# A change to a kernel

A Trainium2 kernel in raw Bass. Each change is traced through the code before it is run; then its result is given, and at the end why.

## The inputs

From the reference program:

~~~python
kernel_name = 'mk_xattn_ffn_d1_seqx_r4_49a15b'
~~~

The reference program's inputs, by name, type and shape:

~~~text
x: float32 [8, 256, 1024]
ctx_4096: float32 [8, 256, 1024]
mask_BxSxS2_ff0: float32 [8, 256, 256]
L0_xattn_wq: float32 [1024, 4096]
L0_xattn_wk: float32 [1024, 1024]
L0_xattn_wv: float32 [1024, 1024]
L0_xattn_wo: float32 [4096, 1024]
L0_ffn_qweight: int32 [8, 1024, 32]
L0_ffn_lut4: float32 [1024, 16]
L0_ffn_lut8: float32 [1024, 256]
L0_ffn_bias: float32 [1024]
~~~

## The kernel

This version passes the check below. Parts that the changes do not touch are left out, as marked.

~~~python
class Steps:
    def __init__(self, eng, sem, base):
        self.eng, self.sem, self.base, self.n = eng, sem, base, 0
    def mark(self, instruction):
        instruction.then_inc(self.sem, 1)
        self.n += 1
    def wait(self):
        self.eng.wait_ge(self.sem, self.base + self.n)
def build_xattn_ffn(nc, x, ctx, mask, wq, wk, wv, wo, qweight, lut4, bias, rope_cos, rope_sin, out):
    from contextlib import ExitStack
    from concourse import mybir
    F32, F32R, I32 = mybir.dt.float32, mybir.dt.float32r, mybir.dt.int32
    ALU, ACT = mybir.AluOpType, mybir.ActivationFunctionType
    P = 128
    NB, S, D = x.shape
    DK = P
    HQ, HKV = wq.shape[1] // DK, wk.shape[1] // DK
    REP = HQ // HKV
    C = D // P
    TS = S // P
    NH = 2
    HB = NB // NH
    HT = HB * TS
    UNITS = HB * REP
# ... lines 25 to 28 left out
    NN = D // BANK
# ... lines 30 to 33 left out
    assert (S, DK, TS, NN, REP, HB, C) == (256, 128, 2, 2, 4, 4, 8)
    A_ROPES = NB * HKV
    HALF_UNITS = HKV * UNITS
    A_WIDE = 1 + NB * TS * NN
    BURST = TS * NN
    HALF_WIDE = HKV * HB * BURST + HT * NN
# ... lines 40 to 47 left out
    K_TURNS = {V1: 4, D0: 5, V3: 6}
# ... lines 49 to 51 left out
    AHEAD, LAG = 2, 3
# ... lines 53 to 57 left out
    for hf in range(NH):
# ... lines 59 to 61 left out
            if hf + 1 < NH and t - 1 >= LN_LAG:
                LN_ORDER.append((hf + 1, 1, t - 1 - LN_LAG))
        if hf + 1 < NH:
            LN_ORDER += [(hf + 1, 1, t) for t in SIDE[hf + 1].values()]
    LN = {key: e for e, key in enumerate(LN_ORDER)}
    LN_SIDE = [(hf, 1, t) for hf in range(NH) for t in SIDE[hf].values()]
    LN_BANKS = {(0, 1, 0): (0, 1), (0, 1, 1): (2, 5), (0, 1, 2): (6, 7), (0, 1, 3): (1, 4), (0, 1, 4): (6, 7)}
    for key in LN_ORDER:
        if key not in LN_SIDE and key not in LN_BANKS:
            LN_BANKS[key] = ((2, 5), (0, 3))[len(LN_BANKS) % 2]
    LN_SPLIT = {key: n + 1 for n, key in enumerate(LN_BANKS)}
    LN_FREE = {key: max([0] + [n for other, n in LN_SPLIT.items() if n < LN_SPLIT[key]
                               and set(LN_BANKS[other]) & set(LN_BANKS[key])]) for key in LN_BANKS}
    x_tiles = x.rearrange("b (t p) d -> (b t) p d", p=P)
    out_tiles = out.rearrange("b (t p) d -> (b t) p d", p=P)
    ctx_tiles = ctx.rearrange("b (t p) d -> b t p d", p=P)
    mask_v = mask.rearrange("b (t p) k -> b p t k", p=P)
    wk_v = wk.rearrange("(c p) n -> c p n", p=P)
    wv_v = wv.rearrange("(c p) n -> c p n", p=P)
    wq_v = wq.rearrange("(c p) (h n) -> h p c n", p=P, n=DK)
    wo_v = wo.rearrange("(h p) n -> h p n", p=DK)
    qw_v = qweight[0:BITS].rearrange("k (t p) w -> t p k w", p=P)
    lut_v = lut4.rearrange("(t p) l -> t p l", p=P)
    bias_v = bias.rearrange("(a n) -> a n", a=1)
    k_scr = nc.dram_tensor("k_scratch", (HKV, NB, P, 2 * S), F32, kind="Internal").ap()
    v_scr = nc.dram_tensor("v_scratch", (NB, TS, 2, P, HKV * DK), F32, kind="Internal").ap()
    w_scr = nc.dram_tensor("w_scratch", (P, 2, C, D), F32, kind="Internal").ap()
    with ExitStack() as stack:
        def sb(name, shape, dt):
            return stack.enter_context(nc.sbuf_tensor(name, shape, dt))
        def sem(name):
            return stack.enter_context(nc.semaphore(name))
        W = sb("weights_split", [P, 2 * C * D], F32R)
        X = sb("acts_split", [P, 2 * C * D], F32R)
        R = sb("small_split", [P, 6144], F32R)
        wk_s = W[:, :].rearrange("p (c l n) -> p c l n", c=C, l=2)
        wv_s = X[:, :].rearrange("p (c l n) -> p c l n", c=C, l=2)
        ctxT = R[:, 0:4096].rearrange("p (c l n) -> p c l n", c=C, l=2)
        k_stage = R[:, 4096:5120].rearrange("p (s l n) -> p s l n", s=2, l=2)
        k_stage_all, v_stage_all = R[:, 4096:5120], R[:, 5120:6144]
        wq_s = W[:, 0:8192].rearrange("p (h c l n) -> p h c l n", h=REP, c=C, l=2)
        wo_s = W[:, 8192:16384].rearrange("p (h l n) -> p h l n", h=REP, l=2)
        xT = X[:, :].rearrange("p (c l n) -> p c l n", c=C, l=2)
        q_s = R[:, 0:2048].rearrange("p (s l n) -> p s l n", s=4, l=2)
        o_s = R[:, 2048:3072].rearrange("p (s l n) -> p s l n", s=2, l=2)
        k_s = R[:, 4096:4608].rearrange("p (l n) -> p l n", l=2)
        v_s = R[:, 4608:5120].rearrange("p (k l n) -> p k l n", k=TS, l=2)
        pT_s = R[:, 5120:6144].rearrange("p (l k n) -> p l k n", l=2, k=TS)
        w4_s = W[:, :].rearrange("p (c l n) -> p c l n", c=C, l=2)
        acc_t = sb("residual", [P, HT * D], F32)
        acc = acc_t[:, :].rearrange("p (t n) -> p t n", t=HT)
        ctx_stage = acc_t[:, 0:2048].rearrange("p (t n) -> p t n", t=TS)
        codes = acc_t[:, 2048:3072].bitcast(I32)
        term_v = acc_t[:, 3072:4096]
        sum_v = acc_t[:, 4096:5120]
        sum_p = acc_t[:, 6144:7168]
        planes = acc_t[:, 7168:7296].bitcast(I32).rearrange("p (k w) -> p k w", k=BITS)
        spread = acc_t[:, 7296:7808].bitcast(I32).rearrange("p (r k w) -> p r k w", r=4, k=BITS)
        nibbles = acc_t[:, 7808:7936].bitcast(I32).rearrange("p (r w) -> p r w", r=4)
        lut_t = acc_t[:, 7936:7936 + LEVELS]
        raw_t = sb("raw", [P, 2 * D], F32)
        raw = raw_t[:, :].rearrange("p (s n) -> p s n", s=2)
        a_raw = [raw[:, 0, :], raw[:, 1, :]] + [acc_t[:, i * D:(i + 1) * D] for i in range(2, A_SLOTS)]
        ln_row = sb("ln_row", [P, D], F32)
        term_p = [acc_t[:, 5120:6144], ln_row[:, :]]
        prob_t = sb("probs", [P, 2 * TS * S], F32)
        probs = prob_t[:, :].rearrange("p (s t k) -> p s t k", s=2, t=TS)
        bias_t = prob_t[:, :]
        mask_t = sb("mask_tile", [P, TS, S], F32)
        rope_x = sb("rope_x", [P, S], F32)
        rope_a = sb("rope_a", [P, S], F32)
        rope_b = sb("rope_b", [P, S], F32)
        ropes = [(rope_x[:, :], rope_a[:, :], rope_b[:, :]), tuple(prob_t[:, i * S:(i + 1) * S] for i in range(3))]
        cos_t = sb("cos_t", [P, S], F32)
        sin_t = sb("sin_t", [P, S], F32)
        ident = sb("ident", [P, P], F32)
        stat_t = sb("row_numbers", [P, 56], F32)
        neg_max, row_max, row_sum, row_inv = (
            stat_t[:, i * 2 * TS:(i + 1) * 2 * TS].rearrange("p (s t) -> p s t", s=2) for i in range(4))
        ln_stat = stat_t[:, 16:40].rearrange("p (s n k) -> p s n k", s=2, n=2)
        ln_mv = stat_t[:, 40:44].rearrange("p (s k) -> p s k", s=2)
        ln_ve, ln_sd, ln_y, ln_e, ln_f, ln_r = (stat_t[:, 44 + 2 * i:46 + 2 * i] for i in range(6))
        bank = [stack.enter_context(nc.psum_tensor(f"bank{i}", [P, BANK], F32)) for i in range(8)]
        ctx_ps = [bank[i] for i in (0, 1, 2, 5)]
        w4_ps = [bank[3], bank[4]]
        k_ps = [bank[3][:, 0:S], bank[4][:, 0:S]]
        q_ps = bank[3][:, 0:S]
        wide_ps = [bank[6], bank[7]]
        out_ps = [bank[1], bank[4], bank[6], bank[7]]
        s_ps = bank[0]
        pT_ps = bank[2]
# ... lines 153 to 160 left out
        k_in, v_in, mask_in = sem("k_in"), sem("v_in"), sem("mask_in")
        w4_in = [sem(f"w4_in{c}") for c in range(C)]
        bias_in = sem("bias_in")
        k_stored = [sem(f"k_stored{s}") for s in range(2)]
# ... lines 165 to 170 left out
        stage_hi, stage_lo = sem("stage_hi"), sem("stage_lo")
        dq_step = sem("dq_step")
        term_ready, term_used = sem("term_ready"), sem("term_used")
        w4_ready, w4_tr = sem("w4_ready"), sem("w4_tr")
        rope_mm, rope_in = sem("rope_mm"), sem("rope_in")
        rope_cosd, rope_sind = sem("rope_cosd"), sem("rope_sind")
        rope_sum, rope_hi, rope_lo = sem("rope_sum"), sem("rope_hi"), sem("rope_lo")
        wide_mm, wide_free = sem("wide_mm"), sem("wide_free")
        s_mm, s_read, s_max = sem("s_mm"), sem("s_read"), sem("s_max")
        exp_done, inv_ready, inv_max = sem("exp_done"), sem("inv_ready"), sem("inv_max")
        p_ready, pT_tr, pT_hi, pT_lo = sem("p_ready"), sem("pT_tr"), sem("pT_hi"), sem("pT_lo")
        o_mm, o_hi, o_lo = sem("o_mm"), sem("o_hi"), sem("o_lo")
        ln_step, ln_var, ln_std = sem("ln_step"), sem("ln_var"), sem("ln_std")
        side_tr, side_hi, side_lo = sem("side_tr"), sem("side_hi"), sem("side_lo")
        ln_rows, ln_tr, ln_hi, ln_lo = sem("ln_rows"), sem("ln_tr"), sem("ln_hi"), sem("ln_lo")
        biased, out_ready, w4_used = sem("biased"), sem("out_ready"), sem("w4_used")
        held = sem("held")
        def beside(hf, u):
            for j in range(2):
                if u - j in SIDE[hf]:
                    return (hf, 1, SIDE[hf][u - j]), j
        def staging(i):
            return (k_stage_all, k_stored[0]) if i in K_TURNS else (v_stage_all, v_stored)
        def hold(eng):
            eng.sem_inc(held, 1)
        block = stack.enter_context(nc.Block())
        @block.sync
        def _(sp):
            def load_piece(src, stage, arrived):
                if len(src.shape) == 3:
                    stage = stage.rearrange("p (c n) -> p c n", c=C)
                sp.dma_start(stage, src).then_inc(arrived, 16)
            def load_raw(k, src, slot):
                sp.wait_ge(w_lo, A_LOW + k - 1)
                load_piece(src, raw[:, slot, :], raw_in[slot])
            for t in range(TS):
                sp.dma_start(ctx_stage[:, t, :], ctx_tiles[0, t]).then_inc(ctx_in[t], 16)
            for k in range(A_PIECES):
                if A_SLOTS <= k < A_SLOTS + C:
                    sp.wait_ge(w_lo, k - A_SLOTS + 1)
                elif k >= A_SLOTS + C:
                    sp.wait_ge(wv_lo, k - A_SLOTS - C + 1)
                load_piece((wk_v, wv_v)[k // C][k % C], a_raw[k % A_SLOTS], a_raw_in[k % A_SLOTS])
                if k == C - 1:
                    sp.dma_start(cos_t[:, :], rope_cos).then_inc(tables_in, 16)
# ... lines 216 to 221 stand in the diff
                    for t in range(TS):
                        sp.dma_start(acc[:, t, :], x_tiles[t]).then_inc(x_in[t], 16)
                    for h in range(2):
                        load_raw(h, wq_v[h], h)
                else:
                    sp.wait_ge(ctx_tr, 4 * b + 4)
                    hold(sp)
                    for t in range(TS):
                        sp.dma_start(ctx_stage[:, t, :], ctx_tiles[b + 1, t]).then_inc(ctx_in[t], 16)
                for g in range(HKV):
                    sp.wait_ge(rope_lo, 2 + b * HKV + g + 1)
                    sp.dma_start(k_scr[g, b], k_stage[:, g % 2].bitcast(F32)
                                 .rearrange("p l n -> p (l n)")).then_inc(k_stored[g % 2], 16)
                if not last:
                    sp.dma_start(planes, qw_v[b + 1]).then_inc(planes_in, 16)
                def store_values(i, t, n):
                    sp.wait_ge(stage_lo, STAGED // 2 + b * STAGED + i + 1)
                    stage, stored = staging(i)
                    sp.dma_start(v_scr[b, t, :, :, n * BANK:(n + 1) * BANK].rearrange("l p n -> p l n"),
                                 stage.bitcast(F32).rearrange("p (l n) -> p l n", l=2)).then_inc(stored, 16)
                def store_weights(i, j):
                    sp.wait_ge(stage_lo, STAGED // 2 + b * STAGED + i + 1)
                    stage, stored = staging(i)
                    dst = w_scr.rearrange("p j k (t n) -> t j p k n", n=P)
                    sp.dma_start(dst[b, j], stage.bitcast(F32).rearrange("p (k n) -> p k n", n=P)
                                 ).then_inc(stored, 16)
                def load_rows(tiles):
                    for t in tiles:
                        sp.dma_start(acc[:, t, :], x_tiles[t]).then_inc(x_in[t], 16)
                store_values(V0, 0, 0)
                store_values(V1, 0, 1)
                store_values(V2, 1, 0)
                store_weights(D0, 0)
                if not last:
                    sp.dma_start(lut_t, lut_v[b + 1]).then_inc(lut_in, 16)
                else:
                    sp.wait_ge(w4_tr, 2 * NB)
                    load_rows((2, 3))
# ... lines 260 to 265 stand in the diff
                if last:
                    load_rows(range(5, HT))
            with sp.Fori(0, NB - 1) as b:
                batch(b)
            batch(NB - 1, last=True)
            sp.wait_ge(k_stored[0], 16 + 16 * NB * (HKV // 2 + len(K_TURNS)))
            sp.wait_ge(k_stored[1], 16 + 16 * NB * (HKV // 2))
# ... lines 273 to 279 stand in the diff
                        n = n0 + b * REP
                        def load_values():
                            sp.wait_ge(o_mm, n + 1)
                            hold(sp)
# ... lines 284 to 296 stand in the diff
                                    load_values()
                                load_raw(piece + REP + g * 2 * REP + h, wo_v[g * REP + h], h % 2)
                        if b == 1:
                            load_raw(piece + REP + g * 2 * REP + REP - 1, wo_v[g * REP + REP - 1], (REP - 1) % 2)
                        if b in (1, 2):
                            load_values()
                        if b >= 2 and not last:
                            for h in (2 * b - 4, 2 * b - 3):
# ... lines 305 to 313 stand in the diff
                        sp.wait_ge(rope_mm, A_ROPES + units)
                    elif c == REP:
                        sp.wait_ge(o_mm, 1 + units - 1)
                    elif c == REP + 1:
                        sp.wait_ge(o_mm, 1 + units)
                    elif c == REP + 2:
                        sp.wait_ge(wide_mm, A_WIDE + hf * HALF_WIDE + HKV * HB * BURST)
                    hold(sp)
                    w4_src = w_scr.rearrange("p j (l c) n -> j c p l n", l=2)
                    sp.dma_start(w4_s[:, c].bitcast(F32), w4_src[c // 4, c % 4]).then_inc(w4_in[c], 16)
                    if c == REP + 1:
                        sp.wait_ge(pT_tr, 2 + units)
                        sp.dma_start(bias_t, bias_v.to_broadcast([P, D])).then_inc(bias_in, 16)
                if hf + 1 < NH:
                    for h in range(2):
                        load_raw(piece + HALF_PIECES + h, wq_v[h], h)
                for t in range(HT):
                    sp.wait_ge(out_ready, hf * HT + t + 1)
                    sp.dma_start(out_tiles[hf * HT + t], acc[:, t, :]).then_inc(out_stored, 16)
                    if hf + 1 < NH:
                        sp.wait_ge(out_stored, 16 * (hf * HT + t + 1))
                        sp.dma_start(acc[:, t, :], x_tiles[(hf + 1) * HT + t]).then_inc(x_in[t], 16)
                        if t == HT - 2:
                            for h in range(2, REP):
                                load_raw(piece + HALF_PIECES + h, wq_v[h], h % 2)
            for hf in range(NH):
                half(hf)
            sp.wait_ge(out_stored, 16 * NH * HT)
        @block.tensor
        def _(pe):
            pe.sem_inc(s_mm, 1)
            pe.sem_inc(o_mm, 1)
            pe.sem_inc(pT_tr, 2)
            pe.sem_inc(wide_mm, 1)
            pe.wait_ge(ident_ok, 1)
            def turn_context(loaded):
                for t in range(TS):
                    pe.wait_ge(ctx_in[t], loaded)
                    for c in range(C):
                        col = (c % 2) * S + t * P
                        last = pe.transpose(ctx_ps[c // 2][:, col:col + P],
                                            ctx_stage[:, t, c * P:(c + 1) * P], ident[:, :])
# ... lines 356 to 366 left out
            def batch(b, last=False):
# ... lines 368 to 380 left out
                def values(t, n, split):
# ... lines 382 to 391 left out
                    done.then_inc(wide_mm, 1)
# ... lines 393 to 409 left out
            with pe.Fori(0, NB - 1) as b:
                batch(b)
            batch(NB - 1, last=True)
            def half(hf):
                piece = A_LOW + hf * HALF_PIECES
                wide0 = A_WIDE + hf * HALF_WIDE
                def query(r, wanted, u, first):
                    b, h = u // REP % HB, u % REP
                    if b == 0:
                        pe.wait_ge(w_lo, wanted)
                    if first and h == 0:
# ... lines 421 to 432 left out
                r_half = A_ROPES + hf * HALF_UNITS
# ... lines 434 to 441 left out
                def step(g, units, first=False, last=False):
                    n0 = hf * HALF_UNITS + g * UNITS
                    w0 = wide0 + g * HB * BURST
                    r0 = r_half + g * UNITS
                    def scores(u):
                        if u % REP == 0:
                            pe.wait_ge(k_in, 16 * (hf * HKV * HB + g * HB + u // REP + 1))
                        pe.wait_ge(rope_lo, 2 + r0 + u + 1)
                        pe.wait_ge(s_read, n0 + u + 1)
                        for t in range(TS):
                            for i, (a, m) in enumerate(PASSES):
                                last = pe.matmul(s_ps[:, t * S:(t + 1) * S],
                                                 q_s[:, u % 4, a, t * P:(t + 1) * P], k_s[:, m, :],
                                                 start=i == 0, stop=i == 2)
                        last.then_inc(s_mm, 1)
# ... lines 457 to 471 left out
                    def attend(u):
                        if u % REP == 0:
                            pe.wait_ge(v_in, 16 * (hf * HKV * HB + g * HB + u // REP + 1))
                        pe.wait_ge(pT_lo, 1 + n0 + u + 1)
                        pe.wait_ge(o_lo, n0 + u + 1)
                        for k in range(TS):
                            for i, (a, m) in enumerate(PASSES):
                                last = pe.matmul(o_ps, v_s[:, k, a, :], pT_s[:, m, k, :],
                                                 start=k == 0 and i == 0, stop=k == TS - 1 and i == 2)
                        last.then_inc(o_mm, 1)
                    def project(u):
                        b, h = u // REP, u % REP
                        if b == 0:
                            pe.wait_ge(w_lo, piece + REP + g * 2 * REP + h + 1)
                        if first and hf == 0 and u == 0:
                            pe.wait_ge(ln_lo, LN_SPLIT[0, 1, 4])
                        pe.wait_ge(o_lo, 1 + n0 + u + 1)
                        for part in range(BURST):
                            t, n = part // NN, part % NN
                            if h == 0:
                                pe.wait_ge(wide_free, w0 - A_WIDE + b * BURST + part + 1)
                            for i, (a, m) in enumerate(PASSES):
                                last = pe.matmul(out_ps[part][:, :], o_s[:, u % 2, a, t * P:(t + 1) * P],
                                                 wo_s[:, h, m, n * BANK:(n + 1) * BANK],
                                                 start=h == 0 and i == 0, stop=h == REP - 1 and i == 2)
                            if h == REP - 1:
                                last.then_inc(wide_mm, 1)
                    for u in units:
                        if not last or u < UNITS:
                            scores(u)
                        side = beside(hf, u) if first else None
                        if side:
                            turn_side(*side, u)
                        if not last or u + AHEAD < UNITS:
                            v = u + AHEAD
                            query(r0 + v, piece + (g + v // UNITS) * 2 * REP + v % REP + 1, v,
                                  first and v < UNITS)
                        if u >= 2 and (not last or u - 2 < UNITS):
                            attend(u - 2)
                        if side:
                            pe.wait_ge(side_lo, 2 * LN_SIDE.index(side[0]) + side[1] + 1)
                        if u >= 1 and (not last or u - 1 < UNITS):
                            turn(u - 1)
                        if last and u == UNITS:
                            turn_rows((hf, 2, 0))
                        if u >= LAG:
                            project(u - LAG)
# ... lines 519 to 527 stand in the diff
                step(HKV - 1, range(LAG, UNITS + LAG), last=True)
                wide_c = wide0 + HKV * HB * BURST
                for t in range(HT):
                    pe.wait_ge(ln_lo, LN_SPLIT[hf, 2, t])
                    for n in range(NN):
                        pe.wait_ge(wide_free, wide_c - A_WIDE + t * NN + n + 1)
                    for c in range(C):
                        if t == 0:
                            pe.wait_ge(w4_in[c], 16 * (hf + 1))
                        for n in range(NN):
                            for i, (a, m) in enumerate(PASSES):
                                last = pe.matmul(out_ps[t % 2 * NN + n][:, :], xT[:, c, a, t * P:(t + 1) * P],
                                                 w4_s[:, c, m, n * BANK:(n + 1) * BANK],
                                                 start=c == 0 and i == 0, stop=c == C - 1 and i == 2)
                            if c == C - 1:
                                last.then_inc(wide_mm, 1)
                        if hf + 1 < NH and t == HT - 1 and c < REP:
                            last.then_inc(w4_used, 1)
                        if c == C // 2 - 1 and t + 1 < HT:
                            turn_rows((hf, 2, t + 1))
                    if hf + 1 < NH and t >= LN_LAG:
                        turn_rows((hf + 1, 1, t - LN_LAG))
            for hf in range(NH):
                half(hf)
        @block.scalar
        def _(act):
            act.sem_inc(rope_in, 2)
            def split_hi(stage, arrived, count, dst):
                act.wait_ge(arrived, 16 * count)
                if len(dst.shape) == 3:
                    stage = stage.rearrange("p (c n) -> p c n", c=C)
                act.activation(dst, stage, ACT.Copy).then_inc(w_hi, 1)
            def rope_copy(n, product, scale, slot=0, slots=1):
                act.wait_ge(rope_cosd, 2 + n - slots + 1)
                act.wait_ge(rope_sind, 2 + n - slots + 1)
                act.wait_ge(rope_mm, n + 1)
                act.activation(ropes[slot][0], product, ACT.Copy, scale=scale).then_inc(rope_in, 1)
            def rope_high(n, dst, slot=0):
                act.wait_ge(rope_sum, n + 1)
                act.activation(dst, ropes[slot][1], ACT.Copy).then_inc(rope_hi, 1)
            def context_high(first, j):
                act.wait_ge(ctx_tr, first + j + 1)
# ... lines 570 to 589 left out
            def batch(b, last=False):
                rope_copy(b * HKV, k_ps[0], 1.0, 0, 2)
                for g in range(HKV):
                    if g + 1 < HKV:
                        rope_copy(b * HKV + g + 1, k_ps[(g + 1) % 2], 1.0, (g + 1) % 2, 2)
                    stored = b * (HKV // 2 + (0 if g % 2 else len(K_TURNS))) + g // 2 + 1
                    act.wait_ge(k_stored[g % 2], 16 * stored)
                    rope_high(b * HKV + g, k_stage[:, g % 2, HI, :], g % 2)
                def staged_high(i, src):
                    if i in K_TURNS:
                        act.wait_ge(k_stored[0], 16 * (b * (HKV // 2 + len(K_TURNS)) + K_TURNS[i] + 1))
# ... lines 601 to 603 left out
                def values_high(i, part):
                    act.wait_ge(wide_mm, 1 + b * TS * NN + part + 1)
# ... lines 606 to 609 left out
                def next_context_high(j):
                    if j < 3:
                        act.wait_ge(ctx_used, 3 * b + j + 1)
                    else:
                        act.wait_ge(wide_mm, 1 + (b + 1) * TS * NN)
                    context_high(4 * (b + 1), j)
                values_high(V0, 0)
                act.wait_ge(k_stored[1], 16 * (b * (HKV // 2) + HKV // 2 + 1))
# ... lines 618 to 627 left out
                else:
                    act.wait_ge(wide_mm, A_WIDE - 1)
# ... lines 630 to 636 left out
            with act.Fori(0, NB - 1) as b:
                batch(b)
            batch(NB - 1, last=True)
            def half(hf):
                seen = A_TURNS + hf * (HALF_PIECES // 2)
                r_half = A_ROPES + hf * HALF_UNITS
# ... lines 643 to 658 left out
                def step(g, units, first=False, last=False):
                    n0 = hf * HALF_UNITS + g * UNITS
# ... lines 661 to 671 left out
                        act.wait_ge(pT_tr, 2 + n0 + u + 1)
                        act.activation(pT_s[:, HI, :, :], pT_ps[:, :].rearrange("p (k n) -> p k n", k=TS),
                                       ACT.Copy).then_inc(pT_hi, 1)
                    def output_high(u):
                        act.wait_ge(o_mm, 1 + n0 + u + 1)
                        act.activation(o_s[:, u % 2, HI, :], o_ps, ACT.Copy).then_inc(o_hi, 1)
                    def side_high(key, j):
                        if j:
                            act.wait_ge(ln_tr, LN[key] + 1)
                        else:
                            act.wait_ge(side_tr, LN_SIDE.index(key) + 1)
                        rows_high(key, 4 * j, pT_ps).then_inc(side_hi, 1)
                    for u in units:
                        short = last and u + AHEAD >= UNITS
                        if first and beside(hf, u):
                            side_high(*beside(hf, u))
                        if not short:
                            exponent(u)
                            rope_copy(r0 + u + AHEAD, q_ps, SCALE)
                        if u >= 2 and (not last or u - 2 < UNITS):
                            output_high(u - 2)
                        if u >= 1 and (not last or u - 1 < UNITS):
                            turned_high(u - 1)
                        if short and u < UNITS:
                            exponent(u)
                        if not last or u + AHEAD < UNITS:
                            rope_high(r0 + u + AHEAD, q_s[:, (u + AHEAD) % 4, HI, :])
                        if first and u + 2 in SIDE[hf]:
                            row_std((hf, 1, SIDE[hf][u + 2]))
                        if last and u == UNITS - 4:
                            row_std((hf, 2, 0))
                        if last and u == UNITS:
                            row_high((hf, 2, 0))
                            row_std((hf, 2, 1))
                        h = (u - WO_SPLIT) % UNITS
                        if h < REP and (not last or u < UNITS):
                            split_hi(raw[:, h % 2, :], raw_in[h % 2],
                                     p0 + (u - WO_SPLIT) // UNITS * REP + h // 2 + 1, wo_s[:, h, HI, :])
                        h = u - WQ_SPLIT
                        if h in range(REP) and not last:
                            split_hi(raw[:, h % 2, :], raw_in[h % 2], p0 + REP // 2 + h // 2 + 1,
                                     wq_s[:, h, :, HI, :])
# ... lines 714 to 723 stand in the diff
                for t in range(HT):
                    if hf + 1 < NH and t >= LN_LAG:
                        row_std((hf + 1, 1, t - LN_LAG))
                    if t + 1 < HT:
                        row_high((hf, 2, t + 1))
                    if t + 2 < HT:
                        row_std((hf, 2, t + 2))
                    if hf + 1 < NH:
                        if t == HT - 1:
                            for h in range(REP):
                                act.wait_ge(w4_used, hf * REP + h + 1)
                                split_hi(raw[:, h % 2, :], raw_in[h % 2], seen + HALF_PIECES // 2 + h // 2 + 1,
                                         wq_s[:, h, :, HI, :])
                        if t >= LN_LAG:
                            row_high((hf + 1, 1, t - LN_LAG))
            for hf in range(NH):
                half(hf)
        @block.vector
        def _(dve):
            dve.sem_inc(rope_sind, 2)
            dve.sem_inc(rope_lo, 2)
            dve.sem_inc(wide_free, BURST)
            dve.sem_inc(s_read, 1)
            dve.sem_inc(pT_lo, 1)
            dve.sem_inc(o_lo, 1)
            dve.sem_inc(stage_lo, STAGED // 2)
            H2 = DK // 2
            def rope_turn(n, slot=0):
                src, _, dst = ropes[slot]
                dve.wait_ge(rope_in, 2 + n + 1)
                dve.tensor_tensor(dst[0:H2], src[H2:DK], sin_t[H2:DK, :], ALU.mult)
                dve.tensor_tensor(dst[H2:DK], src[0:H2], sin_t[0:H2, :], ALU.mult).then_inc(rope_sind, 1)
            def rope_add(n, slot=0):
                _, total, second = ropes[slot]
                dve.wait_ge(rope_cosd, 2 + n + 1)
                dve.wait_ge(rope_sind, 2 + n + 1)
                dve.tensor_tensor(total, total, second, ALU.add).then_inc(rope_sum, 1)
            def rope_low(n, parts, slot=0):
                dve.wait_ge(rope_hi, n + 1)
                dve.tensor_tensor(parts[:, LO, :], ropes[slot][1], parts[:, HI, :].bitcast(F32),
                                  ALU.subtract).then_inc(rope_lo, 1)
            def context_low(first, j):
                dve.wait_ge(ctx_hi, first + j + 1)
# ... lines 767 to 800 left out
            def rows(key):
                s = LN[key] % 2
                col = slice(s, s + 1)
                dve.wait_ge(ln_std, LN[key] + 1)
                ln_steps.mark(dve.reciprocal(ln_y[:, col], ln_sd[:, col]))
                ln_steps.wait()
                ln_steps.mark(dve.tensor_scalar(ln_e[:, col], ln_y[:, col], ln_y[:, col], ln_ve[:, col],
                                                ALU.mult, ALU.mult))
                ln_steps.wait()
                ln_steps.mark(dve.tensor_scalar(ln_f[:, col], ln_e[:, col], -0.5, 1.5, ALU.mult, ALU.add))
                ln_steps.wait()
                ln_steps.mark(dve.tensor_tensor(ln_r[:, col], ln_y[:, col], ln_f[:, col], ALU.mult))
                ln_steps.wait()
                if LN[key]:
                    dve.wait_ge(ln_tr, LN[key])
                dve.tensor_scalar(ln_row[:, :], acc[:, key[2], :], ln_mv[:, s, 0:1], ln_r[:, col],
                                  ALU.subtract, ALU.mult).then_inc(ln_rows, 1)
# ... lines 818 to 839 left out
            def batch(b, last=False):
# ... lines 841 to 889 left out
                if last:
                    rows((0, 1, 0))
# ... lines 892 to 895 left out
                else:
                    rows((0, 1, 1))
# ... lines 898 to 904 left out
                if last:
                    row_stats((0, 1, 2))
                    rows((0, 1, 2))
# ... lines 908 to 910 left out
            with dve.Fori(0, NB - 1) as b:
                batch(b)
            batch(NB - 1, last=True)
            def half(hf):
                wide0 = A_WIDE + hf * HALF_WIDE
                r_half = A_ROPES + hf * HALF_UNITS
# ... lines 917 to 924 left out
                if hf == 0:
                    rows((0, 1, 3))
                    row_low((0, 1, 2))
                    row_stats((0, 1, 4))
                def step(g, units, first=False, last=False):
                    n0 = hf * HALF_UNITS + g * UNITS
                    w0 = wide0 + g * HB * BURST
                    r0 = r_half + g * UNITS
                    def add_mask(u):
                        if u % REP == 0:
                            dve.wait_ge(mask_in, 16 * (hf * HKV * HB + g * HB + u // REP + 1))
                        dve.wait_ge(pT_tr, n0 + u + 1)
                        dve.wait_ge(s_mm, 1 + n0 + u + 1)
                        hold(dve)
                        for t in range(TS):
                            last = dve.tensor_tensor_reduce(
                                out=probs[:, u % 2, t, :], in0=s_ps[:, t * S:(t + 1) * S],
                                in1=mask_t[:, t, :], scale=1.0, scalar=-3.0e38, op0=ALU.add, op1=ALU.max,
                                accum_out=row_max[:, u % 2, t:t + 1])
                        last.then_inc(s_read, 1)
                        dve.wait_ge(s_read, 1 + n0 + u + 1)
# ... lines 946 to 958 left out
                    def add_projection(b):
                        for t in range(TS):
                            for n in range(NN):
                                dve.wait_ge(wide_mm, w0 + b * BURST + t * NN + n + 1)
                                part = acc[:, b * TS + t, n * BANK:(n + 1) * BANK]
                                dve.tensor_tensor(part, part, out_ps[t * NN + n][:, :],
                                                  ALU.add).then_inc(wide_free, 1)
                    def side_low(key, j):
                        dve.wait_ge(side_hi, 2 * LN_SIDE.index(key) + j + 1)
                        rows_low(key, 4 * j, pT_ps).then_inc(side_lo, 1)
                    for u in units:
                        short = last and u + AHEAD >= UNITS
                        if short and u - 2 < UNITS:
                            output_low(u - 2)
                        if not last or u < UNITS:
                            add_mask(u)
                        if first and beside(hf, u):
                            side_low(*beside(hf, u))
                        if first and u + 1 in SIDE[hf]:
                            rows((hf, 1, SIDE[hf][u + 1]))
                        if short and u - 1 < UNITS:
                            turned_low(u - 1)
                        if not last or u < UNITS:
                            invert(u)
                        if not short:
                            rope_turn(r0 + u + AHEAD)
                            if u >= 2:
                                output_low(u - 2)
                            if u >= 1:
                                turned_low(u - 1)
                            rope_add(r0 + u + AHEAD)
                            rope_low(r0 + u + AHEAD, q_s[:, (u + AHEAD) % 4])
                        if u >= LAG and (u - LAG) % REP == REP - 1:
                            add_projection((u - LAG) // REP)
                        if first and u + 2 in SIDE[hf]:
                            row_stats((hf, 1, SIDE[hf][u + 2]))
                        if last and u == UNITS - 4:
                            row_stats((hf, 2, 0))
                        if last and u == UNITS - 3:
                            rows((hf, 2, 0))
                        if last and u == UNITS:
                            row_low((hf, 2, 0))
                            row_stats((hf, 2, 1))
                        if last and u == UNITS + 1:
                            rows((hf, 2, 1))
# ... lines 1004 to 1016 stand in the diff
                wide_c = wide0 + HKV * HB * BURST
                def add_layer(t):
                    dve.wait_ge(biased, hf * HT + t + 1)
                    for n in range(NN):
                        dve.wait_ge(wide_mm, wide_c + t * NN + n + 1)
                        part = acc[:, t, n * BANK:(n + 1) * BANK]
                        dve.tensor_tensor(part, part, out_ps[t % 2 * NN + n][:, :], ALU.add).then_inc(wide_free, 1)
                    dve.wait_ge(wide_free, BURST + wide_c - A_WIDE + (t + 1) * NN)
                    dve.sem_inc(out_ready, 1)
                for t in range(HT):
                    o = t - LN_LAG
                    if t >= 1:
                        add_layer(t - 1)
                    if hf + 1 < NH and o >= 1:
                        row_low((hf + 1, 1, o - 1))
                    if hf + 1 < NH and o >= 0:
                        row_stats((hf + 1, 1, o))
                        rows((hf + 1, 1, o))
                    if t + 1 < HT:
                        row_low((hf, 2, t + 1))
                    if t + 2 < HT:
                        row_stats((hf, 2, t + 2))
                        rows((hf, 2, t + 2))
                add_layer(HT - 1)
                if hf + 1 < NH:
                    row_low((hf + 1, 1, HT - LN_LAG - 1))
            for hf in range(NH):
                half(hf)
        @block.gpsimd
        def _(pool):
            pool.sem_inc(rope_cosd, 2)
            for s in range(2):
                pool.sem_inc(k_stored[s], 16)
            pool.sem_inc(v_stored, 16)
            pool.memset(ident[:, :], 0.0).then_inc(ident_step, 1)
            pool.wait_ge(ident_step, 1)
            pool.affine_select(out=ident[:, :], in_=ident[:, :], compare_op=ALU.not_equal, fill=1.0, base=0,
                               pattern=[[-1, P]], channel_multiplier=1).then_inc(ident_ok, 1)
            def rope_first(n, slot=0, slots=1):
                pool.wait_ge(rope_lo, 2 + n - slots + 1)
                pool.wait_ge(rope_in, 2 + n + 1)
                pool.tensor_tensor(ropes[slot][1], ropes[slot][0], cos_t[:, :], ALU.mult).then_inc(rope_cosd, 1)
# ... lines 1059 to 1070 left out
            def batch(b):
# ... lines 1072 to 1085 left out
            with pool.Fori(0, NB - 1) as b:
                batch(b)
            batch(NB - 1)
# ... lines 1089 to 1092 left out
            def half(hf):
                piece = A_PIECES + hf * HALF_PIECES
                r_half = A_ROPES + hf * HALF_UNITS
# ... lines 1096 to 1101 left out
                def step(g, units, last=False):
                    n0 = hf * HALF_UNITS + g * UNITS
                    r0 = r_half + g * UNITS
                    p0 = piece + REP + g * 2 * REP
                    for u in units:
                        if not last or u < UNITS:
                            pool.wait_ge(inv_ready, n0 + u + 1)
                            hold(pool)
                            for t in range(TS):
                                done = pool.tensor_scalar(probs[:, u % 2, t, :], probs[:, u % 2, t, :],
                                                          row_inv[:, u % 2, t:t + 1], 1.0, ALU.mult, ALU.mult)
                            done.then_inc(p_ready, 1)
                        if not last or u + AHEAD < UNITS:
                            rope_first(r0 + u + AHEAD)
                        h = (u - WO_SPLIT) % UNITS
                        if h < REP and (not last or u < UNITS):
                            split_lo(p0 + (u - WO_SPLIT) // UNITS * 2 * REP + h, h % 2,
                                     wo_s[:, h, HI, :], wo_s[:, h, LO, :])
                        h = u - WQ_SPLIT
                        if h in range(REP) and not last:
                            split_lo(p0 + REP + h, h % 2, wq_s[:, h, :, HI, :], wq_s[:, h, :, LO, :])
                step(0, range(UNITS + LAG))
                with pool.Fori(1, HKV - 1) as g:
                    step(g, range(LAG, UNITS + LAG))
                step(HKV - 1, range(LAG, UNITS + LAG), last=True)
# ... lines 1127 to 1159 left out
~~~

## The check

Each version is built for the chip and then run in the instruction-level simulator with its race detector on. The run must end, and the outputs must be finite and agree with the reference within bounds. A version can fail by a data race, a semaphore race, a deadlock, NaN or inf, wrong values, a read of memory that it has not written, or a refusal by the build. The simulator fills memory that was never written with NaN and refuses most reads of bytes that still belong to an earlier tile.

## Change 1, to the kernel above

~~~diff
--- before.py
+++ after.py
@@ -216,6 +216,14 @@
                     sp.dma_start(sin_t[:, :], rope_sin).then_inc(tables_in, 16)
                     sp.dma_start(planes, qw_v[0]).then_inc(planes_in, 16)
                     sp.dma_start(lut_t, lut_v[0]).then_inc(lut_in, 16)
+            def load_keys(hf, g, b):
+                n = hf * HALF_UNITS + g * UNITS + b * REP
+                sp.wait_ge(s_mm, n + 1)
+                hold(sp)
+                sp.dma_start(k_s.bitcast(F32).rearrange("p l n -> p (l n)"), k_scr[g, hf * HB + b]).then_inc(k_in, 16)
+                sp.wait_ge(s_read, n + 1)
+                hold(sp)
+                sp.dma_start(mask_t[:, :, :], mask_v[hf * HB + b]).then_inc(mask_in, 16)
             def batch(b, last=False):
                 if last:
                     sp.wait_ge(ctx_tr, 4 * NB)
@@ -260,6 +268,9 @@
                     load_raw(2, wq_v[2], 0)
                 store_weights(D1, 1)
                 if last:
+                    sp.wait_ge(k_stored[0], 16 * NB * (HKV // 2 + len(K_TURNS)))
+                    sp.wait_ge(k_stored[1], 16 + 16 * NB * (HKV // 2))
+                    load_keys(0, 0, 0)
                     load_rows((4,))
                     load_raw(3, wq_v[3], 1)
                 store_values(V3, 1, 1)
@@ -273,7 +284,7 @@
             sp.wait_ge(v_stored, 16 + 16 * NB * len(V_TURNS))
             def half(hf):
                 piece = hf * HALF_PIECES
-                def load_step(g, last):
+                def load_step(g, first=False, last=False):
                     n0 = hf * HALF_UNITS + g * UNITS
                     for b in range(HB):
                         batch = hf * HB + b
@@ -284,13 +295,8 @@
                             v_src = v_scr[batch].rearrange("k l p (g n) -> g p (k l) n", n=DK)
                             sp.dma_start(v_s.bitcast(F32).rearrange("p k l n -> p (k l) n"),
                                          v_src[g]).then_inc(v_in, 16)
-                        sp.wait_ge(s_mm, n + 1)
-                        hold(sp)
-                        sp.dma_start(k_s.bitcast(F32).rearrange("p l n -> p (l n)"),
-                                     k_scr[g, batch]).then_inc(k_in, 16)
-                        sp.wait_ge(s_read, n + 1)
-                        hold(sp)
-                        sp.dma_start(mask_t[:, :, :], mask_v[batch]).then_inc(mask_in, 16)
+                        if not (hf == 0 and first and b == 0):
+                            load_keys(hf, g, b)
                         if b == 0:
                             for h in range(REP - 1):
                                 if h == 2:
@@ -305,9 +311,10 @@
                                 load_raw(piece + 2 * REP + g * 2 * REP + h, wq_v[(g + 1) * REP + h], h % 2)
                         if b == HB - 1:
                             load_values()
-                with sp.Fori(0, HKV - 1) as g:
-                    load_step(g, False)
-                load_step(HKV - 1, True)
+                load_step(0, first=True)
+                with sp.Fori(1, HKV - 1) as g:
+                    load_step(g)
+                load_step(HKV - 1, last=True)
                 units = (hf + 1) * HALF_UNITS
                 for c in range(C):
                     if c == 0:
@@ -519,9 +526,10 @@
                 step(0, range(1), first=True)
                 if hf == 0:
                     turn_rows((0, 1, 3))
-                step(0, range(1, LAG), first=True)
+                step(0, range(1, 2), first=True)
                 if hf == 0:
                     turn_rows((0, 1, 4))
+                step(0, range(2, LAG), first=True)
                 step(0, range(LAG, UNITS + LAG), first=True)
                 with pe.Fori(1, HKV - 1) as g:
                     step(g, range(LAG, UNITS + LAG))
@@ -714,10 +722,10 @@
                 step(0, range(1), first=True)
                 if hf == 0:
                     row_high((0, 1, 3))
-                step(0, range(1, LAG), first=True)
+                step(0, range(1, 2), first=True)
                 if hf == 0:
                     row_high((0, 1, 4))
-                step(0, range(LAG, UNITS + LAG), first=True)
+                step(0, range(2, UNITS + LAG), first=True)
                 with act.Fori(1, HKV - 1) as g:
                     step(g, range(LAG, UNITS + LAG))
                 step(HKV - 1, range(LAG, UNITS + LAG), last=True)
@@ -1004,13 +1012,11 @@
                 step(0, range(1), first=True)
                 if hf == 0:
                     row_low((0, 1, 3))
+                    rows((0, 1, 4))
                 step(0, range(1, 2), first=True)
                 if hf == 0:
-                    rows((0, 1, 4))
-                step(0, range(2, LAG), first=True)
-                if hf == 0:
                     row_low((0, 1, 4))
-                step(0, range(LAG, UNITS + LAG), first=True)
+                step(0, range(2, UNITS + LAG), first=True)
                 with dve.Fori(1, HKV - 1) as g:
                     step(g, range(LAG, UNITS + LAG))
                 step(HKV - 1, range(LAG, UNITS + LAG), last=True)
~~~

### Trace

1. The hunks in order.
 - SP hunk 1 adds `load_keys(hf, g, b)`. It waits `s_mm`, loads `k_s` (R[:, 4096:4608]) with an increment on `k_in`, waits `s_read`, and loads `mask_t` with an increment on `mask_in`.
 - SP hunk 2, inside `batch(last=True)` after `store_weights(D1, 1)`: two waits on `k_stored`, then `load_keys(0, 0, 0)`, ahead of `store_values(V3, 1, 1)`.
 - SP hunk 3 changes the `load_step` signature.
 - SP hunk 4 replaces the inline key and mask loads with `load_keys`, skipped for hf 0, first, b 0.
 - SP hunk 5 peels g = 0 out of the Fori.
 - PE hunk: `turn_rows((0, 1, 4))` moves from after u = 2 to after u = 1.
 - ACT hunk: `row_high((0, 1, 4))` moves in the same way.
 - DVE hunk: `rows((0, 1, 4))` moves ahead of u = 1, and `row_low((0, 1, 4))` to after u = 1.

2. Are the initial waits inside `load_keys(0, 0, 0)` satisfiable? n = 0. `s_mm` must reach 1, and `pe.sem_inc(s_mm, 1)` stands at the head of the PE block. `s_read` must reach 1, and `dve.sem_inc(s_read, 1)` gives it. Both are met early, so neither carries any ordering against phase A work. All ordering of this first key load has to come from the `k_stored` waits and from SP program order.

3. What do the `k_stored` waits mean? `k_stored[0]` starts at 16 from the Pool block. Per batch it gains 16 for each even g, HKV//2 of them, and 16 for each entry of `K_TURNS = {V1: 4, D0: 5, V3: 6}`, three in all. Since V1's turn number follows the keys, HKV//2 = 4. A batch therefore adds 7 increments. After all NB batches the value is 16 + 112·NB, which is what the later wait `16 + 16 * NB * (HKV // 2 + len(K_TURNS))` asks. The new wait asks 112·NB, one store fewer. The missing one is V3's of the last batch, not yet issued by SP at that point. So the wait is reachable: 16 + 112·(NB−1) + 16·6 = 112·NB, once D0's store has landed. There is no deadlock here. `k_stored[1]` asks 16 + 64·NB, which is complete after the odd-g stores.

4. Is the semaphore count itself sound? SP has not issued V3's store when it waits at 112·NB, so no other in-flight increment can fill the count: every earlier one is needed. That wait means exactly "D0's store has finished reading the stage".

5. Which bytes are free at that moment? `k_s = R[:, 4096:4608]`, while `k_stage_all = R[:, 4096:5120]`. `staging(i)` returns `(k_stage_all, k_stored[0]) if i in K_TURNS`, and V3 is in K_TURNS. So V3 is staged in R[:, 4096:5120], whose first half is the whole of `k_s`. Does V3 come after the new load? `store_values(V3, 1, 1)` stands below it on SP, so V3's data cannot have left the stage when the key load is issued.

6. Does anything order the ACT write of V3 against the key DMA? ACT's `staged_high` waits `act.wait_ge(k_stored[0], 16 * (b * (HKV // 2 + len(K_TURNS)) + K_TURNS[i] + 1))`. With b = NB−1 and K_TURNS[V3] = 6 this is 16·(7(NB−1) + 7) = 112·NB. That is the very value SP waits for. The same event frees both ACT to write V3's HI part into the stage and SP to start the key DMA into it. ACT takes no wait on `k_in`, at least in the printed part of that path; lines 601 to 603 are left out, but the function's gate is the printed wait, and only PE's `scores` is seen waiting on `k_in`. SP takes no wait on V3's `stage_lo` before the load; that wait, `STAGED // 2 + b * STAGED + i + 1`, sits inside `store_values(V3, ...)`, later.

7. Could the DMA nonetheless be ordered before V3's store? SP issues the key load, then the mask load, rows 4, `load_raw(3, ...)`, then V3's store. None of these waits on `k_in`. The DMA page of the Trainium skill says that two DMAs through one queue are not ordered in their completion and that only the completion semaphore orders them. So V3's store reads R[:, 4096:5120] while the key load may be writing R[:, 4096:4608]. That is a second unordered pair on the same bytes, besides ACT's HI write. DVE's LO write of V3 is a third candidate, since it may fall in the same columns.

8. What would the values be? If the key load lands first, V3's staging overwrites `k_s` with value halves, and the first scores use wrong keys for batch 0, g 0. If it lands between staging and store, `v_scratch` for the last batch is wrong. Either way numbers are damaged as well, but the unordered accesses come first under the race detector, during phase A and before any output exists.

9. Is the source of the key load safe? `k_scr[0, 0]` was stored in batch 0, and its completion is covered by `k_stored[0]`. `mask_t` has no phase A user in the printed lines. Those two are clean.

10. Does skipping the load in `load_step` keep the counts? `k_in` gets one 16 from batch and HB·HKV − 1 from half 0, so PE's `16 * (... + 1)` thresholds still hold; `mask_in` likewise. `load_step(0, first=True)` for hf = 1 does load, because the condition tests hf == 0. The peeled g = 0 plus Fori(1, HKV−1) plus the last step cover every g once.

11. Do the layer-norm moves deadlock? DVE `rows((0, 1, 4))` before u = 1 waits `ln_std` and `ln_tr` at LN[key]; the prior transposition, key (0, 1, 3), is issued by PE after u = 0, and DVE's preceding `row_low` already depended on it. The `row_std` for key 4 is in left-out lines. PE runs u = 1, then `turn_rows` of key 4; ACT and DVE finish u = 1 and then split it. `project(0)` at u = 3 waits `LN_SPLIT[0, 1, 4]`, still earlier work on every engine. Banks (6, 7) are first needed by `project` at u = 3, guarded by that same wait. The three engines keep one relative order, so no cycle appears.

12. Weighing: the layer-norm moves and the peeling look sound. The early key load is released at 112·NB on `k_stored[0]`, identical to the release of V3's staging into overlapping columns, and it precedes V3's store with no completion wait. Wrong scores would follow, but the detector should report the unordered accesses on R[:, 4096:4608] first. A data race is forecast.

Verdict before the run: it fails with a data race (chance of passing: 4 in 100).

### Result

The version failed with a data race.

~~~text
RaceCondition: Single-core race (core 0)
WRITE(small_split) without proper synchronization with prior op READ(small_split) which is DVE instruction #658, but this WRITE is only synchronized with DVE instructions through #657. The current op is SDMA packets on HWDGE queue of SP (qSPDynamicHW) engines 0,1,2,3,4,5,6,7,8,9,10,11,12,13,14,15 (#168 on engine 0).
Prior Instruction I-11748 : DVE TensorTensor wait:S[stage_hi]>=48 out=[dt.float32r@small_split_set+4608:[[6144, 128], [1, 512]]] in=[dt.float32@bank7_set:[[512, 128], [1, 512]], dt.float32@small_split_set+4096:[[6144, 128], [1, 512]]] op=AluOpType.subtract  update:S[stage_lo]++1
Current Instruction I-276 :  SP DMACopy out=[dt.float32@small_split_set+4096:[[6144, 128], [1, 512]]] in=[dt.float32@k_scratch_set:[[512, 128], [1, 512]]] queue=qSPDynamicHW mode=Copy oob_is_err=True cce_op=AluOpType.bypass single_packet=False ant_dge_precooked=True  update:S[k_in]+=16
~~~

## Why change 1 failed

Another version passed the same check. Against the failing version:

~~~diff
--- before.py
+++ after.py
@@ -104,7 +104,7 @@
         xT = X[:, :].rearrange("p (c l n) -> p c l n", c=C, l=2)
         q_s = R[:, 0:2048].rearrange("p (s l n) -> p s l n", s=4, l=2)
         o_s = R[:, 2048:3072].rearrange("p (s l n) -> p s l n", s=2, l=2)
-        k_s = R[:, 4096:4608].rearrange("p (l n) -> p l n", l=2)
+        k_s = R[:, 3072:3584].rearrange("p (l n) -> p l n", l=2)
         v_s = R[:, 4608:5120].rearrange("p (k l n) -> p k l n", k=TS, l=2)
         pT_s = R[:, 5120:6144].rearrange("p (l k n) -> p l k n", l=2, k=TS)
         w4_s = W[:, :].rearrange("p (c l n) -> p c l n", c=C, l=2)
@@ -270,6 +270,7 @@
                 if last:
                     sp.wait_ge(k_stored[0], 16 * NB * (HKV // 2 + len(K_TURNS)))
                     sp.wait_ge(k_stored[1], 16 + 16 * NB * (HKV // 2))
+                    sp.wait_ge(wide_mm, A_WIDE)
                     load_keys(0, 0, 0)
                     load_rows((4,))
                     load_raw(3, wq_v[3], 1)
~~~

`load_keys(0, 0, 0)` writes `k_s`, columns 4096:4608 of `small_split`, while V3 of the last batch still has to pass through `k_stage_all`, 4096:5120. The message shows this pair. DVE reads the HI half at +4096 and writes LO at +4608, from bank7, under `stage_hi>=48`. With NB = 2·4 = 8 and six staged items per batch (V0, V1, V2, D0, D1, V3), 48 is the last item of the last batch, likely V3. The DMA writes +4096.

The added wait asks `k_stored[0]` for 16·8·7 = 896. `staged_high` asks the same value before V3: 16·(7·7 + 6 + 1) = 896. That event frees the stage for V3 and releases the key load too. V3's store is issued later on SP, so nothing orders the load after DVE's read.

In the earlier passing kernel the key load stood after the wait for 16 + 896 = 912, which includes V3's store.

The repair moves `k_s` to 3072:3584, off the stage. Those columns lie in `ctxT` (0:4096), so `sp.wait_ge(wide_mm, A_WIDE)`, 1 + 8·2·2 = 33, holds the load until PE has finished the value matmuls that read it. The move removes the reported overlap; the wait guards the new columns against a race with the readers of `ctxT`.

A chip would likely be harmed (not run): by the code nothing orders the load, which can overwrite HI before DVE or V3's store reads it.

The trace in hindsight. The forecast was right. Step 6 decided it: V3's staging and the key load are released by one value, 112·NB = 896. The counts in steps 3 and 4 hold.

One false touch is in step 7: "DVE's LO write of V3 is a third candidate, since it may fall in the same columns". The LO write is at 4608:5120, outside `k_s`. DVE's read of HI at 4096:4608 is the access that overlaps, and it is the one reported.

Step 6 leaned in part on left-out lines 601 to 603 and step 11 on left-out layer-norm code. The other version keeps the layer-norm moves and passes. The pairs with ACT's HI write and V3's store named in steps 6 and 7 are gone from it, since `k_s` no longer overlaps the stage.

To carry over. When a load into the bytes of a shared staging buffer is hoisted above that buffer's last use, compare its new wait value with the value that lets the next producer fill that buffer; if they are equal, the wait covers the previous user only and, unless something else orders the two, the load races with the next one.
